# A change to a kernel

A Trainium2 kernel in Tile. Each change is traced through the code before it is run; then its result is given, and at the end why.

## The inputs

The reference program's inputs, by name, type and shape:

~~~text
x: float32 [8, 256, 32, 32]
L0_conv_g1: float32 [256]
L0_conv_b1: float32 [256]
L0_conv_wq: float32 [256, 256]
L0_conv_bq: float32 [256]
L0_conv_wk: float32 [256, 256]
L0_conv_bk: float32 [256]
L0_conv_wv: float32 [1024, 256]
L0_conv_bv: float32 [1024]
L0_conv_wp: float32 [256, 1024]
L0_conv_bp: float32 [256]
L0_conv_g2: float32 [256]
L0_conv_b2: float32 [256]
L0_conv_w1: float32 [1024, 256]
L0_conv_bb1: float32 [1024]
L0_conv_w2: float32 [256, 1024]
L0_conv_bb2: float32 [256]
L1_conv_w1: float32 [64, 256]
L1_conv_bn1_g: float32 [64]
L1_conv_bn1_b: float32 [64]
L1_conv_bn1_m: float32 [64]
L1_conv_bn1_v: float32 [64]
L1_conv_woff: float32 [27, 64, 3, 3]
L1_conv_boff: float32 [27]
L1_conv_w2: float32 [64, 64, 3, 3]
L1_conv_dcn_b: float32 [64]
L1_conv_bn2_g: float32 [64]
L1_conv_bn2_b: float32 [64]
L1_conv_bn2_m: float32 [64]
L1_conv_bn2_v: float32 [64]
L1_conv_w3: float32 [256, 64]
L1_conv_bn3_g: float32 [256]
L1_conv_bn3_b: float32 [256]
L1_conv_bn3_m: float32 [256]
L1_conv_bn3_v: float32 [256]
L2_conv_weights: float32 [256, 256, 3, 3]
L2_conv_gamma: float32 [256]
L2_conv_beta: float32 [256]
L3_conv_w_cv1: float32 [128, 256, 3, 3]
L3_conv_bn1_g: float32 [128]
L3_conv_bn1_b: float32 [128]
L3_conv_bn1_m: float32 [128]
L3_conv_bn1_v: float32 [128]
L3_conv_w_dw: float32 [128, 1, 3, 3]
L3_conv_b_dw: float32 [128]
L3_conv_ln_g: float32 [128]
L3_conv_ln_b: float32 [128]
L3_conv_w_inp: float32 [128, 128]
L3_conv_b_inp: float32 [128]
L3_conv_w_off: float32 [128, 72]
L3_conv_b_off: float32 [72]
L3_conv_w_msk: float32 [128, 36]
L3_conv_b_msk: float32 [36]
L3_conv_w_out: float32 [128, 256]
L3_conv_b_out: float32 [256]
L3_conv_bn2_g: float32 [256]
L3_conv_bn2_b: float32 [256]
L3_conv_bn2_m: float32 [256]
L3_conv_bn2_v: float32 [256]
~~~

## The kernel

This version passes the check below. Parts that the changes do not touch are left out, as marked.

~~~python
from contextlib import ExitStack
import concourse.bass as bass
import concourse.tile as tile
from concourse import mybir
from concourse.masks import make_identity
from concourse._compat import with_exitstack
F32 = mybir.dt.float32
BF16 = mybir.dt.bfloat16
I32 = mybir.dt.int32
I16 = mybir.dt.int16
AF = mybir.ActivationFunctionType
ALU = mybir.AluOpType
AX = mybir.AxisListType
PSUM = bass.MemoryType.PSUM
DRAM = bass.MemoryType.DRAM
P = 128
C = 256
H = W = 32
N = H * W
HALF = N // 2
NT = N // P
EPS = 1e-5
NH, KD, HD = 16, 16, 64
DH, HID = NH * HD, 1024
PW = W + 1
PF = 1152
NCH = PF // P
TR = PW * PW
CORNERS = [(0, 0), (0, 1), (1, 0), (1, 1)]
CB = 64
K2 = 9
G3, GC = 4, 32
GK = G3 * K2
VW = W + 2
VF = (H + 4) * VW + 4
SB = 10
SR = SB * 3 * G3
QP = N // 4
_COLS = [
    ("g1", 2), ("b1", 2), ("bq", 4), ("bk", 4), ("bp", 2), ("g2", 2), ("b2", 2), ("bb1", 8), ("bb2", 2),
    ("bn_g", 7), ("bn_b", 7), ("bn_m", 7), ("bn_v", 7),
    ("boff", 1), ("dcn_b", 1), ("gamma", 2), ("beta", 2),
    ("b_dw", 1), ("ln_g", 1), ("ln_b", 1), ("w_dw", 9), ("b_out", 2),
]
COL, NCOL = {}, 0
for _name, _n in _COLS:
    COL[_name] = NCOL
    NCOL += _n
BN_L1A, BN_L1B, BN_L1C, BN_L3A, BN_L3B = 0, 1, 2, 4, 5
def interior(flat, rows=H, row0=0):
    o = (row0 + 1) * PW
    return flat[:, o : o + rows * PW].rearrange("c (r w) -> c r w", w=PW)[:, :, 1 : W + 1]
def tap(flat, t, rows, row0):
    o = (row0 + t // 3) * PW + t % 3
    return flat[:, o : o + rows * PW].rearrange("c (r w) -> c r w", w=PW)[:, :, 0:W]
def window(flat, sx, sy, rows=H, row0=0):
    o = (row0 + sy) * VW + sx
    return flat[:, o : o + rows * VW].rearrange("c (r w) -> c r w", w=VW)[:, :, 0:W]
def pixels(ap):
# ... lines 60 to 76 stand in the diff
        n = 0
        while True:
            best = None
            for engine, ps in waiting.items():
                for p in ps:
                    start = max(busy.get(engine, 0.0), p["ready"])
                    for r in set(p["take"]):
                        k = p["take"].count(r)
                        start = max(start, sorted(self.free[r])[k - 1]) if len(self.free[r]) >= k else float("inf")
                    key = start, p["rank"]
                    if best is None or key < best[0]:
                        best = key, p
            if best is None:
                break
            (start, _), p = best
            assert start < float("inf")
# ... lines 93 to 99 stand in the diff
            for q in p["then"]:
                q["ready"] = max(q["ready"], end + p["lag"])
                q["left"] -= 1
                if not q["left"]:
                    waiting.setdefault(q["engine"], []).append(q)
            if emit and p["f"]:
                p["f"]()
            n += 1
        assert n == len(self.pieces)
        return max(busy.values())
@with_exitstack
def conv_seq_kernel(ctx: ExitStack, tc: tile.TileContext, d: dict, out: bass.AP):
    nc = tc.nc
    x_in = d["x"]
    B = x_in.shape[0]
    const = ctx.enter_context(tc.tile_pool(name="const", bufs=1))
    dram = ctx.enter_context(tc.tile_pool(name="dram", bufs=1, space=DRAM))
    x = const.tile([P, 2, B, N], F32, name="x")
    for b in range(B):
        nc.sync.dma_start(x[:, :, b, :], x_in[b].rearrange("(t p) h w -> p t (h w)", p=P))
    ident = const.tile([P, P], F32, name="ident")
    make_identity(nc, ident)
    eps = const.tile([P, 1], F32, name="eps")
    nc.vector.memset(eps, EPS)
    vec = const.tile([P, NCOL], F32, name="vec")
    nc.scalar.dma_start(vec, d["vec"])
    def col(name, i=0, n=1, p=P):
        o = COL[name] + i
        return vec[:p, o : o + n]
    bn_s = const.tile([P, 7], F32, name="bn_s")
    bn_t = const.tile([P, 7], F32, name="bn_t")
    nc.scalar.activation(bn_s, col("bn_v", 0, 7), AF.Sqrt, bias=eps)
    nc.vector.reciprocal(bn_s, bn_s)
    nc.vector.tensor_mul(bn_s, bn_s, col("bn_g", 0, 7))
    nc.vector.tensor_mul(bn_t, bn_s, col("bn_m", 0, 7))
    nc.vector.tensor_sub(bn_t, col("bn_b", 0, 7), bn_t)
    shift_dcn = const.tile([P, 1], F32, name="shift_dcn")
    nc.vector.tensor_mul(shift_dcn, bn_s[:, BN_L1B : BN_L1B + 1], col("dcn_b"))
    nc.vector.tensor_add(shift_dcn, shift_dcn, bn_t[:, BN_L1B : BN_L1B + 1])
    shift_out = const.tile([P, 2], F32, name="shift_out")
    nc.vector.tensor_mul(shift_out, bn_s[:, BN_L3B : BN_L3B + 2], col("b_out", 0, 2))
    nc.vector.tensor_add(shift_out, shift_out, bn_t[:, BN_L3B : BN_L3B + 2])
    stats = const.tile([P, 3, 2, B * 2, 6], F32, name="stats")
    mv = const.tile([P, 3, 2, 2], F32, name="mv")
    def batch_norm(i, gamma, beta, pre=None):
        for t in range(2):
            nc.vector.bn_aggr(mv[:, i, t, :], stats[:, i, t, :, :].rearrange("p n s -> p (n s)"))
        mean, var = mv[:, i, :, 0], mv[:, i, :, 1]
        s = const.tile([P, 2], F32, name=f"norm_s{i}")
        t_ = const.tile([P, 2], F32, name=f"norm_t{i}")
        if pre is not None:
            nc.vector.tensor_mul(var, var, pre)
            nc.vector.tensor_mul(var, var, pre)
            nc.vector.tensor_mul(mean, mean, pre)
        nc.scalar.activation(s, var, AF.Sqrt, bias=eps)
        nc.vector.reciprocal(s, s)
# ... lines 156 to 158 left out
        if pre is not None:
            nc.vector.tensor_mul(s, s, pre)
        return s, t_
    wide = const.tile([P, 2, HID], F32, name="wide")
    with ExitStack() as s0:
# ... lines 164 to 166 left out
        for dst, name in ((wq, "wqT"), (wk, "wkT")):
# ... lines 168 to 178 left out
        for dst, name in ((bq4, "bq"), (bk, "bk")):
# ... lines 180 to 202 left out
        sp = s0.enter_context(tc.tile_pool(name="a_s", bufs=2))
# ... lines 204 to 281 left out
            ps = ps_s.tile([P, HALF], F32, name="sc")
# ... lines 283 to 285 left out
        avs, sums = {}, {}
# ... lines 287 to 307 left out
        rows = {}
# ... lines 309 to 348 left out
        work = {}
# ... lines 350 to 395 left out
        with tc.manual_schedule(engines={mybir.EngineType.PE, mybir.EngineType.Activation, mybir.EngineType.DVE, mybir.EngineType.Pool}):
# ... lines 397 to 406 left out
    acc_d = dram.tile([B, P, 2, N], I16, name="acc_d")
    scaling = const.tile([P, 2], F32, name="scaling")
    with ExitStack() as s1_:
# ... lines 410 to 441 left out
        ws = w.tile([P, 2, 9, C], BF16, name="ws")
# ... lines 443 to 445 left out
        sb = s1_.enter_context(tc.tile_pool(name="b_sb", bufs=2))
        hp = s1_.enter_context(tc.tile_pool(name="b_h", bufs=10))
        one = s1_.enter_context(tc.tile_pool(name="b_one", bufs=1))
        gp = s1_.enter_context(tc.tile_pool(name="b_g", bufs=3))
        pm = s1_.enter_context(tc.tile_pool(name="b_pm", bufs=2, space=PSUM))
        po = s1_.enter_context(tc.tile_pool(name="b_po", bufs=1, space=PSUM))
        pl = s1_.enter_context(tc.tile_pool(name="b_pl", bufs=3, space=PSUM))
        pw = s1_.enter_context(tc.tile_pool(name="b_pw", bufs=1, space=PSUM))
        pc = s1_.enter_context(tc.tile_pool(name="b_pc", bufs=1, space=PSUM))
# ... lines 455 to 457 left out
        work = Order(y=2, pm=2, hid=10, po=1, pl=3, idx=2, wts=2, g=3, near=2, samp=2, pc=1, ac=2)
        T = {}
        def piece(key, engine, time, rank, after, f, *args, take=(), give=(), lag=Order.LAG):
            T[key] = work.add(engine, time, rank, [T[a] for a in after if a in T], lambda: f(*args), take, give, lag)
# ... lines 462 to 628 left out
                sts[b] = one.tile([P, 4, N], F32, name="st"), one.tile([P, HALF], F32, name="st8")
# ... lines 630 to 674 left out
        def convolve_copy(b, o, h):
            ac = sb.tile([P, HALF], I16, name="ac")
# ... lines 677 to 684 left out
        for b in range(B):
            r = 100 * b
            for h in range(2):
                piece(("y", b, h), "DVE", 1.1, r, [("y", b - 1 + h, 1 - h)], normed, b, h, take=["y"])
                for i in range(8):
                    k = b, h, i
                    last = [("h", b, h, i - 1)] if i else [("h", b, 0, 7)] if h else [("o", 0, 1, 1, 1)] if b == 1 else [("h", b - 1, 1, 7)]
# ... lines 692 to 694 left out
                for t in range(2):
                    for i in range(2):
                        after = [("c", b, h, j) for j in range(4 * i, 4 * i + 4)]
                        before = ("o", b, h, t, 0) if i else ("o", b, h, 0, 1) if t else ("o", b - 1 + h, 1 - h, 1, 1)
                        piece(
                            ("o", b, h, t, i), "PE", 3.5, r - 10, [*after, before], mlp_out, b, h, t, i,
                            take=[] if i else ["po"], give=["hid"] * 4 * t,
# ... lines 702 to 716 left out
            piece(("pc", b), "DVE", 5.5, r, [("pm", b)], places_cells, b, take=["idx", "wts"], give=["pl"])
            for t in range(NT):
                piece(("g", b, t), "POOL", 11.25, NT * b + t, [("pc", b), ("tw", b)], gather, b, t,
                      take=["g"], give=["idx"] if t == NT - 1 else [], lag=3.0)
                piece(("n", b, t), "ACT", 0.2, -300, [("pc", b)] + [("n", b - (t == 0), (t - 1) % NT)], near_weights, b, t, take=["near"])
                for i in range(2):
                    take = ["samp"] if t % 2 == i == 0 else []
                    give = ["g", "near"] + ["wts"] * (t == NT - 1) if i else []
                    after = [("s", b, t, 0)] if i else [("g", b, t), ("n", b, t), ("s", b - (t == 0), (t - 1) % NT, 1)]
                    piece(("s", b, t, i), "DVE", (3.7, 3.15)[i], -200, after, sample, b, t, i, take=take, give=give)
                if t % 2:
                    u = t // 2
                    for j in range(3):
                        give = ["samp"] if j == 2 else []
                        piece(("u", b, u, j), "PE", (1.1, 1.1, 0.6)[j], -400, [("s", b, t if j else t - 1, 1), ("u", b, u, j - 1)], turn, b, u, j, take=["pl"], give=give)
                        piece(("uc", b, u, j), "ACT", (0.6, 0.6, 0.36)[j], -400, [("u", b, u, j), ("k", b - 1)], turn_copy, b, u, j, give=["pl"])
            piece(("k", b), "PE", 5.4, -400, [("uc", b, u, j) for u in range(4) for j in range(3)], contract, b, take=["pl"])
            piece(("kr", b), "ACT", 0.8, -400, [("k", b), ("e", b - 1, 0), ("e", b - 1, 1)], contract_relu, b, give=["pl"])
            for t in range(2):
                piece(("e", b, t), "PE", 1.2, -400, [("kr", b)], expand, b, t, take=["pl"] * 2)
                piece(("ea", b, t), "DVE", 1.45, -300, [("e", b, t)], expand_add, b, t, give=["pl"] * 2)
                piece(("er", b, t), "ACT", 1.15, -300, [("ea", b, t)], expand_relu, b, t)
        for b in range(B):
            for t in range(2):
                piece(("x", b, t), "ACT", 1.05, -100, [("er", b, t)] + [("v", b - 2, o, h) for o, h in halves], sign, b, t)
            for o, h in halves:
                k = b, o, h
                piece(("v", *k), "PE", 3.9, 100 * b + 330, [("x", b, 0), ("x", b, 1), ("p", min(b + 4, B - 1))], convolve, *k, take=[("pc", "pl")[b == B - 1]])
                piece(("vs", *k), "DVE", 0.7, -500, [("v", *k)], convolve_stats, *k)
                piece(("vc", *k), "ACT", 0.6, -300, [("vs", *k)], convolve_copy, *k, take=["ac"], give=[("pc", "pl")[b == B - 1]])
                piece(("vd", *k), "SP", 0.4, 0, [("vc", *k)], lambda: None, give=["ac"])
        with tc.manual_schedule(engines={mybir.EngineType.PE, mybir.EngineType.Activation, mybir.EngineType.DVE, mybir.EngineType.Pool}):
            s2, t2 = batch_norm(1, col("g2", 0, 2), col("b2", 0, 2))
            work.run()
        s3, t3 = batch_norm(2, col("gamma", 0, 2), col("beta", 0, 2), pre=scaling)
    with ExitStack() as s3_:
        w = s3_.enter_context(tc.tile_pool(name="d_w", bufs=1))
        wc = w.tile([P, 2, 9, P], F32, name="wc")
        nc.sync.dma_start(wc, d["l3_wcv1"].rearrange("(t p) k o -> p t k o", p=P))
        winp = w.tile([P, P], F32, name="winp")
        nc.sync.dma_start(winp, d["l3_winp"])
        wout = w.tile([P, C], F32, name="wout")
        nc.sync.dma_start(wout, d["l3_wout"])
        binp = w.tile([P, 1], F32, name="binp")
        nc.sync.dma_start(binp, d["l3_binp"].unsqueeze(1))
        wom0 = w.tile([P, 3 * GK], F32, name="wom0")
        nc.sync.dma_start(wom0, d["l3_wom"])
        bom0 = w.tile([P, 3 * GK], F32, name="bom0")
        nc.sync.dma_start(bom0, d["l3_bom"].partition_broadcast(P))
        wom = w.tile([P, 3 * GK], F32, name="wom")
        bom = w.tile([P, 3 * GK], F32, name="bom")
        for src, dst in ((wom0, wom), (bom0, bom)):
            for i in range(2):
                nc.vector.tensor_copy(
                    dst[:, i * GK : (i + 1) * GK].rearrange("p (k g) -> p g k", g=G3),
                    src[:, i : 2 * GK : 2].rearrange("p (g k) -> p g k", k=K2),
                )
            nc.vector.tensor_copy(
                dst[:, 2 * GK :].rearrange("p (k g) -> p g k", g=G3), src[:, 2 * GK :].rearrange("p (g k) -> p g k", k=K2),
            )
        center = w.tile([P, P], F32, name="center")
        nc.vector.tensor_scalar_add(center, ident, -1.0 / P)
        mean_w = w.tile([P, 32], F32, name="mean_w")
        nc.vector.memset(mean_w, 1.0 / P)
        ones3 = w.tile([P, P], F32, name="ones3")
# ... lines 782 to 959 stand in the diff
        nc.tensor.transpose(ps[:1, :P], most, ident)
        far = const.tile([1, 1], F32, name="far")
        nc.vector.tensor_reduce(far, ps[:1, :P], AX.X, ALU.max)
        nc.vector.tensor_scalar(far, far, 1.0, None, ALU.is_gt)
        flag = const.tile([1, 1], I32, name="flag")
        nc.vector.tensor_copy(flag, far)
    with tc.If(nc.values_load(flag[0:1, 0:1]) > 0):
        with ExitStack() as s3_:
            w = s3_.enter_context(tc.tile_pool(name="d_w", bufs=1))
            wc = w.tile([P, 2, 9, P], F32, name="wc")
            nc.sync.dma_start(wc, d["l3_wcv1"].rearrange("(t p) k o -> p t k o", p=P))
            winp = w.tile([P, P], F32, name="winp")
            nc.sync.dma_start(winp, d["l3_winp"])
            wom = w.tile([P, 3 * GK], F32, name="wom")
            nc.sync.dma_start(wom, d["l3_wom"])
            wout = w.tile([P, C], F32, name="wout")
            nc.sync.dma_start(wout, d["l3_wout"])
            binp = w.tile([1, P], F32, name="binp")
            nc.sync.dma_start(binp, d["l3_binp"].unsqueeze(0))
            inside = w.tile([1, PF], F32, name="inside")
            nc.sync.dma_start(inside, d["inside"].unsqueeze(0))
            bom = w.tile([P, 3 * GK], F32, name="bom")
            nc.sync.dma_start(bom, d["l3_bom"].partition_broadcast(P))
            grid = w.tile([P, NT, GK, 2], F32, name="grid3")
            nc.sync.dma_start(grid, d["grid3"])
            first = w.tile([P, GK], F32, name="first")
            nc.sync.dma_start(first, d["first"].partition_broadcast(P))
            mean_w = w.tile([P, P], F32, name="mean_w")
            nc.vector.memset(mean_w, 1.0 / P)
            xpad = w.tile([P, 2, PF], F32, name="xpad")
            nc.gpsimd.memset(xpad, 0.0)
            h3s = [w.tile([P, PF], F32, name=f"h3_{i}") for i in range(2)]
            for t in h3s:
                nc.gpsimd.memset(t, 0.0)
            sb = s3_.enter_context(tc.tile_pool(name="d_sb", bufs=2))
            one = s3_.enter_context(tc.tile_pool(name="d_one", bufs=1))
            gp = s3_.enter_context(tc.tile_pool(name="d_g", bufs=6))
            pp = s3_.enter_context(tc.tile_pool(name="d_ps", bufs=8, space=PSUM))
            def bank3():
                return pp.tile([P, 512], F32, name="ps")
            def l3_front(b):
                for t in range(2):
                    nc.scalar.copy(interior(xpad[:, t, :]), pixels(x[:, t, b, :]))
                h3 = h3s[b % 2]
                for h in range(2):
                    ps = bank3()
                    n = 0
                    for t in range(2):
                        for k in range(9):
                            nc.tensor.matmul(
                                ps, wc[:, t, k, :], tap(xpad[:, t, :], k, H // 2, h * H // 2), start=n == 0, stop=n == 17,
                            )
                            n += 1
                    nc.scalar.activation(
                        interior(h3, H // 2, h * H // 2), pixels(ps), AF.Silu,
                        bias=bn_t[:, BN_L3A : BN_L3A + 1], scale=bn_s[:, BN_L3A : BN_L3A + 1],
                    )
                v = sb.tile([P, NCH, P], F32, name="v3")
                for c0 in range(0, NCH, 4):
                    c1_ = min(c0 + 4, NCH)
                    ps = bank3()
                    for ch in range(c0, c1_):
                        dst = ps[:, (ch - c0) * P : (ch - c0 + 1) * P]
# ... lines 1023 to 1025 left out
                table = dram.tile([G3 * TR, 4 * GC], F32, name=f"table3_{b}")
# ... lines 1027 to 1029 left out
                dw = one.tile([P, N], F32, name="dw")
                dwv = pixels(dw)
                nc.vector.tensor_scalar(dwv, tap(h3, 0, H, 0), col("w_dw", 0), col("b_dw"), ALU.mult, ALU.add)
                for k in range(1, 9):
                    nc.vector.scalar_tensor_tensor(dwv, tap(h3, k, H, 0), col("w_dw", k), dwv, ALU.mult, ALU.add)
                ge = one.tile([P, N], F32, name="ge")
                for h in range(2):
                    cols = slice(h * HALF, (h + 1) * HALF)
# ... lines 1038 to 1040 left out
                    sq = sb.tile([P, HALF], F32, name="sq")
# ... lines 1042 to 1048 left out
                om = one.tile([P, NT, 3 * GK], F32, name="om")
# ... lines 1050 to 1059 left out
                mask = one.tile([P, NT, GK], F32, name="mask")
                top = one.tile([P, NT, G3], F32, name="top")
# ... lines 1062 to 1099 left out
                    res = sb.tile([P, 2, HALF], F32, name="res")
# ... lines 1101 to 1126 left out
    def cols(a, n):
        p = np.zeros(n * P, f)
        p[: a.size] = a
        return p.reshape(n, P).T
# ... lines 1131 to 1143 left out
    row, column = pix // W, pix % W
# ... lines 1145 to 1180 left out
~~~

## The check

Each version is built for the chip and then run in the instruction-level simulator with its race detector on. The run must end, and the outputs must be finite and agree with the reference within bounds. A version can fail by a data race, a semaphore race, a deadlock, NaN or inf, wrong values, a read of memory that it has not written, or a refusal by the build. The simulator fills memory that was never written with NaN and refuses most reads of bytes that still belong to an earlier tile. Tile gives a tile its slot at its first write; tiles of one tag take their slots in the order in which the code first writes them, while other ready work may be reordered; a deadlock over slots is found when the kernel is built. The race detector takes semaphore waits and drains, with what follows from them, as order. Queue order serves between TensorE's matmuls and transposes, except in the row-tile case below; on another engine it does not order a compute instruction's write after an earlier compute instruction's read, whatever the distance. It also counts as data races, when nothing orders them, two engines on one PSUM bank and 32-partition quadrant, reads included; two matmuls from different row tiles of one tiling mode into one bank and quadrant; and two Pool instructions in which different Q7 cores both read or both write the same 16 partitions, the cores being counted from each operand's start partition. A wait on an engine's compute instruction covers its earlier compute instructions. Most reads of SBUF or PSUM bytes last written under another tensor's name are refused, padding included.

## Change 1, to the kernel above

~~~diff
--- before.py
+++ after.py
@@ -60,17 +60,21 @@
     return ap.rearrange("c (r w) -> c r w", w=W)
 class Order:
     LAG = 0.15
+    TABLE = 1.28
     def __init__(self, **rings):
         self.pieces, self.free = [], {r: [0.0] * n for r, n in rings.items()}
-    def add(self, engine, time, rank, after, f=None, take=(), give=(), lag=LAG):
-        p = dict(engine=engine, time=time, rank=rank, f=f, take=take, give=give, lag=lag, then=[], left=0, ready=0.0)
+    def add(self, engine, time, rank, after, f=None, take=(), give=(), lag=LAG, kind=None):
+        p = dict(
+            engine=engine, time=time, rank=rank, f=f, take=take, give=give, lag=lag, kind=kind,
+            then=[], left=0, ready=0.0,
+        )
         for q in after:
             q["then"].append(p)
             p["left"] += 1
         self.pieces.append(p)
         return p
     def run(self, emit=True):
-        busy, waiting = {}, {}
+        busy, waiting, table = {}, {}, None
         for p in self.pieces:
             if not p["left"]:
                 waiting.setdefault(p["engine"], []).append(p)
@@ -93,7 +97,11 @@
             waiting[p["engine"]].remove(p)
             for r in p["take"]:
                 self.free[r].remove(min(self.free[r]))
-            end = busy[p["engine"]] = start + p["time"]
+            end = start + p["time"]
+            if p["kind"]:
+                end += self.TABLE * (table != p["kind"])
+                table = p["kind"]
+            busy[p["engine"]] = end
             p["start"] = start
             for r in p["give"]:
                 self.free[r].append(end + self.LAG)
@@ -782,178 +790,332 @@
         nc.vector.memset(ones3, 1.0)
         identb = w.tile([P, P], BF16, name="identb")
         nc.vector.tensor_copy(identb, ident)
-        xpad = w.tile([P, 2, PF], F32, name="xpad")
-        nc.gpsimd.memset(xpad, 0.0)
-        h3s = [w.tile([P, PF], F32, name=f"h3_{i}") for i in range(2)]
+        xpads = [w.tile([P, PF], F32, name=f"xpad{t}") for t in range(2)]
+        h3s = [w.tile([P, PF], F32, name=f"h3_{i}") for i in range(3)]
         v3s = [w.tile([P, VF], F32, name=f"v3_{i}") for i in range(2)]
-        for t in h3s + v3s:
+        for t in xpads + h3s + v3s:
             nc.gpsimd.memset(t, 0.0)
         largest = w.tile([P, B], F32, name="largest")
-        sb = s3_.enter_context(tc.tile_pool(name="d_sb", bufs=2))
+        sel = w.tile([SR, SB, P], BF16, name="sel")
         one = s3_.enter_context(tc.tile_pool(name="d_one", bufs=1))
-        gp = s3_.enter_context(tc.tile_pool(name="d_g", bufs=4))
+        two = s3_.enter_context(tc.tile_pool(name="d_two", bufs=2))
+        lp = s3_.enter_context(tc.tile_pool(name="d_l", bufs=3))
+        gp = s3_.enter_context(tc.tile_pool(name="d_g", bufs=6))
         pp = s3_.enter_context(tc.tile_pool(name="d_ps", bufs=2, space=PSUM))
-        pw = s3_.enter_context(tc.tile_pool(name="d_pw", bufs=2, space=PSUM))
+        pc = s3_.enter_context(tc.tile_pool(name="d_pc", bufs=1, space=PSUM))
+        pd = s3_.enter_context(tc.tile_pool(name="d_pd", bufs=1, space=PSUM))
+        pw = s3_.enter_context(tc.tile_pool(name="d_pw", bufs=3, space=PSUM))
         pa = s3_.enter_context(tc.tile_pool(name="d_pa", bufs=1, space=PSUM))
         def bank3():
             return pp.tile([P, 512], F32, name="ps")
         group = w.tile([P, G3], F32, name="group")
         nc.vector.tensor_reduce(group, ident.rearrange("p (g c) -> p g c", c=GC), AX.X, ALU.add)
-        sel = w.tile([SR, SB, P], BF16, name="sel")
-        for s in range(SB):
-            spread = sb.tile([P, SB, 3, G3], F32, name="spread")
-            nc.vector.memset(spread, 0.0)
-            nc.vector.tensor_copy(spread[:, s], group.unsqueeze(1).to_broadcast([P, 3, G3]))
-            ps = bank3()
-            nc.tensor.transpose(ps[:SR, :P], spread.rearrange("p s q g -> p (s q g)"), ident)
-            nc.vector.tensor_copy(sel[:, s, :], ps[:SR, :P])
-        def front(b):
-            ac = sb.tile([P, 2, N], I16, name="ac")
-            nc.sync.dma_start(ac, acc_d[b])
+        by_pe = [range(1, 25, 4) if b < 4 else range(1, 25, 2) for b in range(B)]
+        by_pool = [[s for s in range(25) if s not in by_pe[b]] for b in range(B)]
+        work = Order(
+            port=1, ld=3, xp0=1, xp1=1, h3=3, v3=2, ln=1, wt=1, wT=2, pr=6, part=2, res=3, spread=2,
+            ps=2, pc=1, pd=1, pw=3, pa=1,
+        )
+        T, S = {}, {}
+        def piece(key, engine, time, rank, after, f, *args, take=(), give=(), lag=Order.LAG, kind=None, port=False):
+            if port:
+                take, give = [*take, "port"], [*give, "port"]
+            T[key] = work.add(engine, time, rank, [T[a] for a in after if a in T], lambda: f(*args), take, give, lag, kind)
+        def cols(h):
+            return slice(h * HALF, (h + 1) * HALF)
+        def spread_rows(s, i):
+            if i == 0:
+                S["spread", s] = lp.tile([P, SB, 3, G3], F32, name="spread", bufs=2)
+                nc.vector.memset(S["spread", s], 0.0)
+                nc.vector.tensor_copy(S["spread", s][:, s], group.unsqueeze(1).to_broadcast([P, 3, G3]))
+            elif i == 1:
+                S["sel", s] = bank3()
+                nc.tensor.transpose(S["sel", s][:SR, :P], S.pop(("spread", s)).rearrange("p s q g -> p (s q g)"), ident)
+            else:
+                nc.vector.tensor_copy(sel[:, s, :], S.pop(("sel", s))[:SR, :P])
+        def load(b, t):
+            S["ac", b, t] = lp.tile([P, N], I16, name="ac")
+            nc.sync.dma_start(S["ac", b, t], acc_d[b, :, t, :])
+        def normed3(b, t, h):
+            S["n", b, t, h] = bank3()
+            nc.scalar.activation(S["n", b, t, h], S["ac", b, t][:, cols(h)], AF.Identity, bias=t3[:, t : t + 1], scale=s3[:, t : t + 1])
+        def add_normed(b, t, h):
+            xs = x[:, t, b, cols(h)]
+            nc.vector.tensor_add(xs, S.pop(("n", b, t, h)), xs)
+        def border(b, t):
+            nc.scalar.copy(interior(xpads[t]), pixels(x[:, t, b, :]))
+        def convolve3(b, h, t, k):
+            if t == k == 0:
+                S["c", b, h] = pc.tile([P, HALF], F32, name="pc")
+            nc.tensor.matmul(
+                S["c", b, h], wc[:, t, k, :], tap(xpads[t], k, H // 2, h * H // 2), start=t == k == 0, stop=t == 1 and k == 8,
+            )
+        def silu(b, h):
+            nc.scalar.activation(
+                interior(h3s[b % 3], H // 2, h * H // 2), pixels(S.pop(("c", b, h))), AF.Silu,
+                bias=bn_t[:, BN_L3A : BN_L3A + 1], scale=bn_s[:, BN_L3A : BN_L3A + 1],
+            )
+        def values(b, h):
+            S["v", b, h] = bank3()
+            nc.tensor.matmul(S["v", b, h], winp, tap(h3s[b % 3], 4, H // 2, h * H // 2), start=True, stop=True)
+        def values_copy(b, h):
+            nc.scalar.activation(window(v3s[b % 2], 2, 2, H // 2, h * H // 2), pixels(S.pop(("v", b, h))), AF.Identity, bias=binp)
+        def depthwise(b, h, k):
+            v = tap(h3s[b % 3], k, H // 2, h * H // 2)
+            if k == 0:
+                S["d", b, h] = pd.tile([P, HALF], F32, name="pd")
+                nc.scalar.activation(pixels(S["d", b, h]), v, AF.Identity, bias=col("b_dw"), scale=col("w_dw", 0))
+            else:
+                dst = pixels(S["d", b, h] if k < 8 else wide[:, 0, cols(h)])
+                nc.vector.scalar_tensor_tensor(dst, v, col("w_dw", k), pixels(S["d", b, h]), ALU.mult, ALU.add)
+        def depthwise_part(b, h, j):
+            for k in range(1 + 2 * j, 3 + 2 * j):
+                depthwise(b, h, k)
+        def centered(b, h):
+            S["z", b, h] = bank3()
+            nc.tensor.matmul(S["z", b, h], center, wide[:, 0, cols(h)], start=True, stop=True)
+        def centered_copy(b, h, i):
+            if h == i == 0:
+                S["sq", b] = one.tile([P, N], F32, name="sq")
+            if i == 0:
+                nc.scalar.activation(S["sq", b][:, cols(h)], S["z", b, h], AF.Square)
+            else:
+                nc.scalar.copy(wide[:, 1, cols(h)], S.pop(("z", b, h)))
+        def variances(b):
+            S["var", b] = bank3()
+            for j in range(4):
+                nc.tensor.matmul(
+                    S["var", b][32 * j : 32 * j + 32, :QP], mean_w, S["sq", b][:, j * QP : (j + 1) * QP], start=True, stop=True,
+                )
+        def deviations(b):
+            S["rs", b] = one.tile([P, QP], F32, name="rs")
+            nc.scalar.activation(S["rs", b], S.pop(("var", b))[:, :QP], AF.Sqrt, bias=eps)
+        def inverse(b):
+            nc.vector.reciprocal(S["rs", b], S["rs", b])
+        def inverse_spread(b, h):
+            S["is", b, h] = bank3()
+            for j in range(2):
+                r = slice(32 * (2 * h + j), 32 * (2 * h + j) + 1)
+                nc.tensor.matmul(S["is", b, h][:, j * QP : (j + 1) * QP], ones3[r, :], S["rs", b][r, :], start=True, stop=True)
+        def scaled(b, h):
+            ce = wide[:, 1, cols(h)]
+            nc.vector.tensor_mul(ce, S.pop(("is", b, h)), ce)
+        def gelu(b, h):
+            nc.scalar.activation(wide[:, 0, cols(h)], wide[:, 1, cols(h)], AF.Gelu, bias=col("ln_b"), scale=col("ln_g"))
+        def offsets3(b, h):
+            S["o", b, h] = bank3()
+            for t in range(4):
+                nc.tensor.matmul(
+                    S["o", b, h][:, t * 108 : (t + 1) * 108], wide[:, 0, (4 * h + t) * P : (4 * h + t + 1) * P], wom, start=True, stop=True,
+                )
+        def offsets3_add(b, h):
+            if h == 0:
+                S["om", b] = one.tile([P, NT, 3 * GK], F32, name="om")
+            nc.vector.tensor_add(
+                S["om", b][:, 4 * h : 4 * h + 4, :], S.pop(("o", b, h))[:, :432].rearrange("p (t o) -> p t o", o=108),
+                bom.unsqueeze(1).to_broadcast([P, 4, 108]),
+            )
+        def hats(b, i):
+            off = S["om", b][:, :, : 2 * GK]
+            if i == 0:
+                S["hat", b] = one.tile([P, 3, NT, 2 * GK], F32, name="hat")
+            hat = S["hat", b]
+            if i == 0:
+                nc.scalar.activation(hat[:, 1], off, AF.Abs)
+            elif i == 1:
+                nc.scalar.activation(hat[:, 0], off, AF.Relu, scale=-1.0)
+            elif i == 2:
+                nc.scalar.activation(hat[:, 2], off, AF.Relu)
+            elif i == 3:
+                nc.vector.tensor_reduce(largest[:, b : b + 1], hat[:, 1].rearrange("p t o -> p (t o)"), AX.X, ALU.max)
+            else:
+                nc.vector.tensor_scalar(hat[:, 1], hat[:, 1], -1.0, 1.0, ALU.mult, ALU.add)
+        def masks(b, i):
+            mt = S["om", b][:, :, 2 * GK :].rearrange("p t (k g) -> p t k g", g=G3)
+            if i == 0:
+                S["top", b] = one.tile([P, NT, G3], F32, name="top")
+                S["mask", b] = one.tile([P, NT, GK], F32, name="mask")
+            top, mask = S["top", b], S["mask", b]
+            mk = mask.rearrange("p t (k g) -> p t k g", g=G3)
+            tb = top.unsqueeze(2).to_broadcast([P, NT, K2, G3])
+            if i == 0:
+                nc.vector.tensor_reduce(top, mt.rearrange("p t k g -> p t g k"), AX.X, ALU.max)
+            elif i == 1:
+                nc.vector.tensor_sub(mk, mt, tb)
+            elif i == 2:
+                nc.scalar.activation(mask, mask, AF.Exp)
+            elif i == 3:
+                nc.vector.tensor_reduce(top, mk.rearrange("p t k g -> p t g k"), AX.X, ALU.add)
+                nc.vector.reciprocal(top, top)
+            else:
+                nc.vector.tensor_mul(mk, mk, tb)
+        def weights(b, i, j):
+            on = nc.gpsimd if b else nc.vector
+            if i < 0:
+                S["ws", b] = one.tile([P, NT, 5, 5 * G3], F32, name="ws")
+                nc.gpsimd.memset(S["ws", b], 0.0)
+                S["mx", b] = one.tile([P, 3, NT, GK], F32, name="mx")
+                return
+            hat = S["hat", b]
+            if j < 0:
+                on.tensor_mul(S["mx", b][:, i], hat[:, i, :, :GK], S["mask", b])
+            elif j == 0:
+                S["pt", b, i] = one.tile([P, 3, NT, GK], F32, name="pt")
+                on.tensor_mul(S["pt", b, i], hat[:, :, :, GK:], S["mx", b][:, i].unsqueeze(1).to_broadcast([P, 3, NT, GK]))
+            else:
+                win = S["ws", b][:, :, i : i + 3, (j - 1) * G3 : (j + 2) * G3]
+                on.tensor_add(win, win, S["pt", b, i][:, j - 1].rearrange("p t (a c) -> p t a c", a=3))
+        def parts(b, i, rest):
+            if i == rest == 0:
+                S["parts", b] = one.tile([P, NT, 25, 3, G3], BF16, name="parts")
+            wv_ = S["ws", b].rearrange("p t a (c g) -> p t (a c) g", g=G3)
+            part = S["parts", b][:, :, :, i, :]
+            if rest:
+                nc.vector.tensor_sub(wv_, wv_, part)
+            else:
+                nc.scalar.copy(part, wv_)
+        def rows(i):
+            return SR if i < 2 else 300 - 2 * SR
+        def turned3(b, i):
+            S["t", b, i] = pp.tile([P, N], BF16, name="ps")
+            pf = S["parts", b].rearrange("p t s q g -> p t (s q g)")
+            for t in range(NT):
+                nc.tensor.transpose(S["t", b, i][: rows(i), t * P : (t + 1) * P], pf[:, t, i * SR : i * SR + rows(i)], identb)
+        def turned3_copy(b, i):
+            if i == 0:
+                S["wT", b] = two.tile([SR, 3, N], BF16, name="wT")
+            nc.scalar.copy(S["wT", b][: rows(i), i, :], S.pop(("t", b, i))[: rows(i), :])
+        def shift_weights(b, h, s):
+            i, r = divmod(s, SB)
+            S["pw", b, h, s] = pw.tile([P, HALF], F32, name="pw")
+            nc.tensor.matmul(S["pw", b, h, s], sel[: rows(i), r, :], S["wT", b][: rows(i), i, cols(h)], start=True, stop=True)
+        def product(b, h, s):
+            S["pr", b, h, s] = gp.tile([P, HALF], F32, name="pr")
+            v = window(v3s[b % 2], s // 5, s % 5, H // 2, h * H // 2)
+            nc.vector.tensor_mul(pixels(S["pr", b, h, s]), pixels(S.pop(("pw", b, h, s))), v)
+        def add_pe(b, h, s):
+            on_pe = by_pe[b]
+            if s == on_pe[0]:
+                S["acc", b, h] = pa.tile([P, HALF], F32, name="pa")
+            nc.tensor.matmul(S["acc", b, h], ident, S.pop(("pr", b, h, s)), start=s == on_pe[0], stop=s == on_pe[-1])
+        def add_pool(b, h, n):
+            on_pool = by_pool[b]
+            if n == 1:
+                S["part", b, h] = two.tile([P, HALF], F32, name="part")
+                nc.gpsimd.tensor_add(S["part", b, h], S.pop(("pr", b, h, on_pool[0])), S.pop(("pr", b, h, on_pool[1])))
+            else:
+                nc.gpsimd.tensor_add(S["part", b, h], S["part", b, h], S.pop(("pr", b, h, on_pool[n])))
+        def add_both(b, h):
+            nc.vector.tensor_add(S["part", b, h], S.pop(("acc", b, h)), S["part", b, h])
+        def outward(b, h, t):
+            S["out", b, h, t] = bank3()
+            nc.tensor.matmul(S["out", b, h, t], wout[:, t * P : (t + 1) * P], S["part", b, h], start=True, stop=True)
+        def outward_silu(b, h, t):
+            S["res", b, h, t] = lp.tile([P, HALF], F32, name="res")
+            i = BN_L3B + t
+            nc.scalar.activation(
+                S["res", b, h, t], S.pop(("out", b, h, t)), AF.Silu, bias=shift_out[:, t : t + 1], scale=bn_s[:, i : i + 1],
+            )
+        def add_input(b, h, t):
+            nc.gpsimd.tensor_add(S["res", b, h, t], S["res", b, h, t], x[:, t, b, cols(h)])
+        def store(b, h, t):
+            nc.sync.dma_start(out[b].rearrange("(t p) h w -> p t (h w)", p=P)[:, t, cols(h)], S.pop(("res", b, h, t)))
+        for i in range(SB):
+            piece(("sel", i, 0), "DVE", 0.4, 60, [], spread_rows, i, 0, take=["spread"])
+            piece(("sel", i, 1), "PE", 0.25, 60, [("sel", i, 0)], spread_rows, i, 1, take=["ps"], give=["spread"])
+            piece(("sel", i, 2), "DVE", 0.25, 60, [("sel", i, 1)], spread_rows, i, 2, give=["ps"])
+        for b in range(B):
+            r = 100 * b
             for t in range(2):
-                xs = x[:, t, b, :]
-                nc.vector.scalar_tensor_tensor(xs, ac[:, t, :], s3[:, t : t + 1], xs, ALU.mult, ALU.add)
-                nc.vector.tensor_scalar_add(xs, xs, t3[:, t : t + 1])
-                nc.scalar.copy(interior(xpad[:, t, :]), pixels(xs))
-            h3, v3 = h3s[b % 2], v3s[b % 2]
+                piece(("ld", b, t), "SP", 0.5, r, [], load, b, t, take=["ld"], lag=5.0)
+                for h in range(2):
+                    piece(("n", b, t, h), "ACT", 0.75, r, [("ld", b, t)], normed3, b, t, h, take=["ps"], give=["ld"] * h)
+                    piece(("a", b, t, h), "DVE", 0.68, r, [("n", b, t, h)], add_normed, b, t, h, give=["ps"])
+                piece(("xp", b, t), "ACT", 1.08, r, [("a", b, t, 0), ("a", b, t, 1)], border, b, t, take=[f"xp{t}"])
+            last = ("c", b - 1, 1, 1, 8)
             for h in range(2):
-                ps = bank3()
-                n = 0
                 for t in range(2):
                     for k in range(9):
-                        nc.tensor.matmul(
-                            ps, wc[:, t, k, :], tap(xpad[:, t, :], k, H // 2, h * H // 2), start=n == 0, stop=n == 17,
-                        )
-                        n += 1
-                nc.scalar.activation(
-                    interior(h3, H // 2, h * H // 2), pixels(ps), AF.Silu,
-                    bias=bn_t[:, BN_L3A : BN_L3A + 1], scale=bn_s[:, BN_L3A : BN_L3A + 1],
-                )
+                        c = b, h, t, k
+                        take = ["pc"] if t == k == 0 else []
+                        give = [f"xp{t}"] if h == 1 and k == 8 else []
+                        piece(("c", *c), "PE", 0.86, r + 100, [("xp", b, t), last], convolve3, *c, take=take, give=give)
+                        last = "c", *c
+                piece(("si", b, h), "ACT", 0.78, r, [last], silu, b, h, take=["h3"] * (1 - h), give=["pc"], kind="silu")
             for h in range(2):
-                ps = bank3()
-                nc.tensor.matmul(ps, winp, tap(h3, 4, H // 2, h * H // 2), start=True, stop=True)
-                nc.scalar.activation(window(v3, 2, 2, H // 2, h * H // 2), pixels(ps), AF.Identity, bias=binp)
-            dw = wide[:, 0, :]
-            dwv = pixels(dw)
-            nc.vector.tensor_scalar(dwv, tap(h3, 0, H, 0), col("w_dw", 0), col("b_dw"), ALU.mult, ALU.add)
-            for k in range(1, 9):
-                nc.vector.scalar_tensor_tensor(dwv, tap(h3, k, H, 0), col("w_dw", k), dwv, ALU.mult, ALU.add)
-            ce = wide[:, 1, :]
-            sq = one.tile([P, N], F32, name="sq")
+                piece(("v", b, h), "PE", 0.86, r, [("si", b, 0), ("si", b, 1), ("v", b, h - 1)], values, b, h, take=["ps"] + ["v3"] * (1 - h))
+                piece(("vc", b, h), "ACT", 0.69, r, [("v", b, h)], values_copy, b, h, give=["ps"])
+                piece(("d", b, h, -1), "ACT", 0.72, r, [("si", b, 0), ("si", b, 1)], depthwise, b, h, 0, take=["pd"])
+                for j in range(4):
+                    give = (["pd"] + ["h3"] * h) if j == 3 else []
+                    piece(("d", b, h, j), "DVE", 1.44, r, [("d", b, h, j - 1)], depthwise_part, b, h, j, take=["ln"] if h == 0 and j == 3 else [], give=give)
             for h in range(2):
-                cols = slice(h * HALF, (h + 1) * HALF)
-                ps = bank3()
-                nc.tensor.matmul(ps, center, dw[:, cols], start=True, stop=True)
-                nc.scalar.copy(ce[:, cols], ps)
-                nc.scalar.activation(sq[:, cols], ps, AF.Square)
-            ps = bank3()
-            for j in range(4):
-                nc.tensor.matmul(ps[32 * j : 32 * j + 32, :QP], mean_w, sq[:, j * QP : (j + 1) * QP], start=True, stop=True)
-            rs = one.tile([P, QP], F32, name="rs")
-            nc.scalar.activation(rs, ps[:, :QP], AF.Sqrt, bias=eps)
-            nc.vector.reciprocal(rs, rs)
-            for j in range(4):
-                ps = bank3()
-                nc.tensor.matmul(ps[:, :QP], ones3[32 * j : 32 * j + 1, :], rs[32 * j : 32 * j + 1, :], start=True, stop=True)
-                cols = slice(j * QP, (j + 1) * QP)
-                nc.vector.tensor_mul(ce[:, cols], ps[:, :QP], ce[:, cols])
-            ge = dw
-            nc.scalar.activation(ge, ce, AF.Gelu, bias=col("ln_b"), scale=col("ln_g"))
-            om = one.tile([P, NT, 3 * GK], F32, name="om")
+                piece(("z", b, h), "PE", 0.86, r, [("d", b, h, 3), ("z", b, h - 1)], centered, b, h, take=["ps"])
+                piece(("zs", b, h), "ACT", 0.62, r, [("z", b, h), ("zs", b, h - 1)], centered_copy, b, h, 0)
+                piece(("zc", b, h), "ACT", 0.6, r, [("zs", b, h)], centered_copy, b, h, 1, give=["ps"])
+            piece(("var", b), "PE", 0.8, r, [("zs", b, 0), ("zs", b, 1)], variances, b, take=["ps"])
+            piece(("dev", b), "ACT", 0.48, r, [("var", b)], deviations, b, give=["ps"], kind="sqrt")
+            piece(("inv", b), "DVE", 1.74, r, [("dev", b)], inverse, b)
             for h in range(2):
-                ps = bank3()
-                for t in range(4):
-                    nc.tensor.matmul(
-                        ps[:, t * 108 : (t + 1) * 108], ge[:, (4 * h + t) * P : (4 * h + t + 1) * P], wom, start=True, stop=True,
+                piece(("is", b, h), "PE", 0.86, r, [("inv", b)], inverse_spread, b, h, take=["ps"])
+                piece(("sc", b, h), "DVE", 0.68, r, [("is", b, h), ("zc", b, h)], scaled, b, h, give=["ps"])
+                piece(("ge", b, h), "ACT", 0.68, r, [("sc", b, h)], gelu, b, h, kind="gelu")
+                piece(("o", b, h), "PE", 1.1, r, [("ge", b, h), ("o", b, h - 1)], offsets3, b, h, take=["ps"] + ["wt"] * (1 - h), give=["ln"] * h)
+                piece(("oa", b, h), "DVE", 0.6, r, [("o", b, h), ("oa", b, h - 1)], offsets3_add, b, h, give=["ps"])
+            om = [("oa", b, 0), ("oa", b, 1)]
+            piece(("ms", b, 0), "DVE", 0.7, r, om, masks, b, 0)
+            piece(("ms", b, 1), "DVE", 0.45, r, [("ms", b, 0)], masks, b, 1, port=True)
+            piece(("ms", b, 2), "ACT", 0.44, r, [("ms", b, 1)], masks, b, 2, kind="exp")
+            piece(("ms", b, 3), "DVE", 1.0, r, [("ms", b, 2)], masks, b, 3)
+            piece(("ms", b, 4), "DVE", 0.45, r, [("ms", b, 3)], masks, b, 4, port=True)
+            for i in range(3):
+                piece(("ha", b, i), "ACT", 0.67, r, om + [("ha", b, i - 1)], hats, b, i)
+            piece(("ha", b, 3), "DVE", 0.72, r + 90, [("ha", b, 0)], hats, b, 3)
+            piece(("ha", b, 4), "DVE", 0.54, r, [("ha", b, 3)], hats, b, 4)
+            piece(("w", b, -1), "POOL", 0.9, r, om, weights, b, -1, 0)
+            ready = [("ms", b, 4), ("w", b, -1)] + [("ha", b, i) for i in (1, 2, 4)]
+            last = []
+            for i in range(3):
+                for j in range(-1, 4):
+                    time = (0.75, 2.1, 0.75, 0.75, 0.75)[j + 1] if b else (0.4, 1.06, 0.47, 0.47, 0.47)[j + 1]
+                    piece(("w", b, i, j), "POOL" if b else "DVE", time, r, ready + last, weights, b, i, j, port=True)
+                    last = [("w", b, i, j)]
+            for i in range(3):
+                piece(("p", b, i, 0), "ACT", 0.86, r, last, parts, b, i, 0)
+                last = [("p", b, i, 0)]
+                if i < 2:
+                    piece(("p", b, i, 1), "DVE", 1.0, r, last, parts, b, i, 1, port=True)
+                    last = [("p", b, i, 1)]
+            for i in range(3):
+                piece(("t", b, i), "PE", 1.0, r, last + [("t", b, i - 1)], turned3, b, i, take=["ps"], give=["wt"] if i == 2 else [])
+                piece(("tc", b, i), "ACT", 1.0, r, [("t", b, i), ("tc", b, i - 1)], turned3_copy, b, i, take=["wT"] if i == 0 else [], give=["ps"])
+            r = 100 * b + 150
+            for h in range(2):
+                k = b, h
+                for s in range(25):
+                    last = s == 24 and h == 1
+                    before = ("g", *k, s - 1) if s else ("g", b, 0, 24) if h else ("g", b - 1, 1, 24)
+                    after = [("tc", b, s // SB), before] + ([("sel", s % SB, 2)] if b == h == 0 else [])
+                    piece(("g", *k, s), "PE", 0.25, r, after, shift_weights, *k, s, take=["pw"], give=["wT"] if last else [])
+                    piece(("pr", *k, s), "DVE", 0.68, r, [("g", *k, s), ("vc", b, 0), ("vc", b, 1)], product, *k, s, take=["pr"], give=["pw"] + ["v3"] * last)
+                on_pe, on_pool = by_pe[b], by_pool[b]
+                for s in on_pe:
+                    after = [("pr", *k, s)] + ([("ap", *k, s - on_pe.step)] if s > on_pe[0] else [])
+                    piece(("ap", *k, s), "PE", 0.86, r, after, add_pe, *k, s, take=["pa"] if s == on_pe[0] else [], give=["pr"])
+                for n in range(1, len(on_pool)):
+                    after = [("pr", *k, on_pool[n])] + [("pr", *k, on_pool[0]) if n == 1 else ("ao", *k, n - 1)]
+                    piece(
+                        ("ao", *k, n), "POOL", 1.25, r, after, add_pool, *k, n,
+                        take=["part"] if n == 1 else [], give=["pr"] * (1 + (n == 1)), port=True,
                     )
-                nc.vector.tensor_add(
-                    om[:, 4 * h : 4 * h + 4, :], ps[:, :432].rearrange("p (t o) -> p t o", o=108),
-                    bom.unsqueeze(1).to_broadcast([P, 4, 108]),
-                )
-            off = om[:, :, : 2 * GK]
-            hat = one.tile([P, 3, NT, 2 * GK], F32, name="hat")
-            nc.scalar.activation(hat[:, 0], off, AF.Relu, scale=-1.0)
-            nc.scalar.activation(hat[:, 2], off, AF.Relu)
-            nc.scalar.activation(hat[:, 1], off, AF.Abs)
-            nc.vector.tensor_reduce(largest[:, b : b + 1], hat[:, 1].rearrange("p t o -> p (t o)"), AX.X, ALU.max)
-            nc.vector.tensor_scalar(hat[:, 1], hat[:, 1], -1.0, 1.0, ALU.mult, ALU.add)
-            mt = om[:, :, 2 * GK :].rearrange("p t (k g) -> p t k g", g=G3)
-            top = one.tile([P, NT, G3], F32, name="top")
-            mask = one.tile([P, NT, GK], F32, name="mask")
-            mk = mask.rearrange("p t (k g) -> p t k g", g=G3)
-            tb = top.unsqueeze(2).to_broadcast([P, NT, K2, G3])
-            nc.vector.tensor_reduce(top, mt.rearrange("p t k g -> p t g k"), AX.X, ALU.max)
-            nc.vector.tensor_sub(mk, mt, tb)
-            nc.scalar.activation(mask, mask, AF.Exp)
-            nc.vector.tensor_reduce(top, mk.rearrange("p t k g -> p t g k"), AX.X, ALU.add)
-            nc.vector.reciprocal(top, top)
-            nc.vector.tensor_mul(mk, mk, tb)
-            ws = one.tile([P, NT, 5, 5 * G3], F32, name="ws")
-            nc.vector.memset(ws, 0.0)
-            mx = one.tile([P, 3, NT, GK], F32, name="mx")
-            nc.vector.tensor_mul(mx, hat[:, :, :, :GK], mask.unsqueeze(1).to_broadcast([P, 3, NT, GK]))
-            for i in range(3):
-                pt = one.tile([P, 3, NT, GK], F32, name="pt", bufs=2)
-                nc.vector.tensor_mul(pt, hat[:, :, :, GK:], mx[:, i].unsqueeze(1).to_broadcast([P, 3, NT, GK]))
-                for j in range(3):
-                    win = ws[:, :, i : i + 3, j * G3 : (j + 3) * G3]
-                    nc.vector.tensor_add(win, win, pt[:, j].rearrange("p t (a c) -> p t a c", a=3))
-            parts = one.tile([P, NT, 25, 3, G3], BF16, name="parts")
-            wv_ = ws.rearrange("p t a (c g) -> p t (a c) g", g=G3)
-            for i in range(3):
-                nc.scalar.copy(parts[:, :, :, i, :], wv_)
-                if i < 2:
-                    nc.vector.tensor_sub(wv_, wv_, parts[:, :, :, i, :])
-            wT = sb.tile([SR, 3, N], BF16, name="wT")
-            pf = parts.rearrange("p t s q g -> p t (s q g)")
-            for i in range(3):
-                r = SR if i < 2 else 300 - 2 * SR
-                ps = pp.tile([P, N], BF16, name="ps")
-                for t in range(NT):
-                    nc.tensor.transpose(ps[:r, t * P : (t + 1) * P], pf[:, t, i * SR : i * SR + r], identb)
-                nc.scalar.copy(wT[:r, i, :], ps[:r, :])
-            return v3, wT
-        def back(b, v3, wT):
-            acc = pa.tile([P, N], F32, name="acc")
-            part = sb.tile([P, N], F32, name="part")
-            on_pe = [s for s in range(25) if s % 5 in (1, 3)]
-            on_pool = [s for s in range(25) if s not in on_pe]
-            held = None
-            for s in range(25):
-                i, r = divmod(s, SB)
-                k = SR if i < 2 else 300 - 2 * SR
-                ps = pw.tile([P, N], F32, name="pw")
-                for h in range(2):
-                    cols = slice(h * HALF, (h + 1) * HALF)
-                    nc.tensor.matmul(ps[:, cols], sel[:k, r, :], wT[:k, i, cols], start=True, stop=True)
-                pr = gp.tile([P, N], F32, name="pr")
-                nc.vector.tensor_mul(pixels(pr), pixels(ps), window(v3, s // 5, s % 5))
-                if s in on_pe:
-                    for h in range(2):
-                        cols = slice(h * HALF, (h + 1) * HALF)
-                        nc.tensor.matmul(acc[:, cols], ident, pr[:, cols], start=s == on_pe[0], stop=s == on_pe[-1])
-                elif s == on_pool[0]:
-                    held = pr
-                elif s == on_pool[1]:
-                    nc.gpsimd.tensor_add(part, held, pr)
-                else:
-                    nc.gpsimd.tensor_add(part, part, pr)
-            nc.vector.tensor_add(part, acc, part)
-            for h in range(2):
-                cols = slice(h * HALF, (h + 1) * HALF)
-                res = sb.tile([P, 2, HALF], F32, name="res")
+                piece(("ab", *k), "DVE", 0.68, r - 100, [("ap", *k, on_pe[-1]), ("ao", *k, len(on_pool) - 1)], add_both, *k, give=["pa"])
                 for t in range(2):
-                    ps = bank3()
-                    nc.tensor.matmul(ps, wout[:, t * P : (t + 1) * P], part[:, cols], start=True, stop=True)
-                    i = BN_L3B + t
-                    nc.scalar.activation(res[:, t, :], ps, AF.Silu, bias=shift_out[:, t : t + 1], scale=bn_s[:, i : i + 1])
-                nc.gpsimd.tensor_add(res, res, x[:, :, b, cols])
-                nc.sync.dma_start(out[b].rearrange("(t p) h w -> p t (h w)", p=P)[:, :, cols], res)
-        ahead = front(0)
-        for b in range(B):
-            nxt = front(b + 1) if b + 1 < B else None
-            back(b, *ahead)
-            ahead = nxt
+                    piece(("ow", *k, t), "PE", 0.86, r - 100, [("ab", *k)], outward, *k, t, take=["ps"], give=["part"] * t)
+                    piece(("os", *k, t), "ACT", 0.78, r - 50, [("ow", *k, t)], outward_silu, *k, t, take=["res"], give=["ps"], kind="silu")
+                    piece(("oi", *k, t), "POOL", 1.25, r - 100, [("os", *k, t)], add_input, *k, t, port=True)
+                    piece(("st", *k, t), "SP", 0.5, r, [("oi", *k, t)], store, *k, t, give=["res"])
+        with tc.manual_schedule(engines={mybir.EngineType.PE, mybir.EngineType.Activation, mybir.EngineType.DVE, mybir.EngineType.Pool}):
+            work.run()
         most = w.tile([P, 1], F32, name="most")
         nc.vector.tensor_reduce(most, largest, AX.X, ALU.max)
         ps = bank3()
~~~

### Trace

1. Hunks in order.
- `Order`: adds `TABLE` and `kind`, and `end` grows by 1.28 when the table changes.
- Setup: `xpads` are two tiles, `h3s` becomes three, and `sel` moves. Pools are now `one`, `two`, `lp` (3), `gp` (6), and PSUM `pp` 2, `pc` 1, `pd` 1, `pw` 3, `pa` 1.
- `front` and `back` are replaced by piece functions, the rings of `Order`, the piece list, and `work.run()` under `manual_schedule`.
- Work moves to half images of 512 columns. The accumulators `acc`, `part` and `pr` halve. The inverse deviations are spread two quarters per bank.

2. `Order.run`. Each pick takes the smallest `start`. Successors start no earlier than the `end` of what they follow, and a ring slot comes back at `end + LAG`. Adding `TABLE` only makes `end` later, so emission stays monotone. A take is therefore emitted after the give that feeds it.

3. PSUM space. `[P, 512]` F32 is 2048 bytes, one bank, and `pp.tile([P, N], BF16)` is 1024 × 2 = 2048 bytes, also one. The total is 2+1+1+3+1 = 8 banks, exactly all of them. SBUF: `pr` goes from 4 × 4 KiB to 6 × 2 KiB, `part` from 8 to 4 KiB and `res` from 8 to 6 KiB. The third `h3` adds 4.5 KiB. Growth is small.

4. Do the `ps` holders always drain? `n` gives through `a`, `v` through `vc`, `z` through `zc`, `is` through `sc`, and `o` through `oa`. The awkward one is `("tc", b, 0)`, which takes `wT` while `t(b,0)` and `t(b,1)` may hold both `ps` slots. `wT` comes back at `g(b-2,1,24)`, which can depend on `part`, freed by `ow`, which takes `ps`. A cycle would need `t(b)` to run while two `part` tiles of images b-3 and b-2 are still held. `ow` ranks at 100(b-2)+50 and `t` at 100b, so the times disfavour it. It remains a small possibility, and it would surface at `assert start < float("inf")`.

5. Is `wide` guarded? `d(b,0,3)` takes `ln`, and `o(b,1)` gives it. `d(b,1,3)` takes no `ln`, yet it writes `wide[:, 0, cols(1)]`. Its chain starts at `d(b,1,-1)` with `take=["pd"]`, and the only `pd` slot is given by `d(b,0,3)`. So half 1 follows the `ln` take, since `d(b,0,-1)` stands first in the list and wins the tie for `pd`. `z` reads column block 0 before `ge` overwrites it, through `sc`, `is`, `inv`, `dev`, `var`, `zs`. Guarded.

6. `h3` reuse: `si(b+3,0)` needs `give=["pd"] + ["h3"]` from `d(b,1,3)`, but `values(b, h)` reads the same tile and gives nothing. If `v(b)` were held by `v3` until `pr(b-2,1,24)`, `si(b+3)` could be emitted first and change its data. Three more images of convolution cost 3 × 36 × 0.86 = 93 on PE, besides the shifts and additions. The two-image lag of `v3` should end sooner. Unlikely, though no line forbids it.

7. Single-buffer tiles `om`, `hat`, `mask`, `mx`, `pt`, `ws` and `parts`: `o(b,0)` takes `wt`, which `t(b-1,2)` gives. All readers of the earlier image precede that through `ready`, the `w` chain, the `p` chain and `t`. `ha(b,3)` precedes `ha(b,4)`, which is in `ready`. Closed by `ready = [("ms", b, 4), ("w", b, -1)] + ...`.

8. Accumulation by hand, b=0: `by_pe` = 1,5,9,13,17,21, with start at 1 and stop at 21. `on_pool` has 19 entries: n=1 pops s=0 and s=2, n=18 pops s=24. For b=4, `by_pe` has 12 entries, 1 to 23, and 13 remain. Each `pr` is popped once. `ab` waits for both chains. `pa` holds one group in its own bank, and `ident` supplies 128 rows, so successive additions share one row tile.

9. `variances`: four matmuls write `S["var", b][32 * j : 32 * j + 32, :QP]` in one bank. Each contracts 128 partitions with M=32, so these are column tiles in different quadrants. The Trainium skill's TensorE page places column tiles by the output's start partition, and its PSUM page lets different column tiles access one bank together. No conflict here.

10. `inverse_spread` has the opposite shape:
`S["is", b, h] = bank3()` once, then for j in 0, 1
`r = slice(32 * (2 * h + j), 32 * (2 * h + j) + 1)` and
`nc.tensor.matmul(S["is", b, h][:, j * QP : (j + 1) * QP], ones3[r, :], S["rs", b][r, :], ...)`.
For h=0, j=0 the operands sit at partition 0 and the output is columns 0–255, all 128 partitions. For j=1 the operands sit at partition 32 and the output is columns 256–511, again all 128. For h=1 the rows are 64 and 96. Each contracts K=1, so the matmul occupies one 32-row tile of the array. Thus j=0 is row tile 0 and j=1 is row tile 32, in one tiling mode.
Bytes 0–1023 and 1024–2047 are the same 2 KiB bank, in all four quadrants.

11. Does anything order the two? They are consecutive on PE, within one piece, with no consumer between them: `sc` reads only after both. Queue order does not serve across row tiles. "PSUM — Partial Sum Buffer" in the Trainium skill says two TensorE writes from different row tiles of one tiling mode into one bank and quadrant collide, and disjoint columns do not help. It measured an error from 4 fp32 columns up, and here there are 256. Tile's dependency tracking leaves two TensorE instructions to queue order, and its notes name just this exception. The removed loop ran `ps = bank3()` inside `for j in range(4)`, so neighbouring row tiles wrote different banks, and reuse of a bank went through the Vector read that released it. The new code drops that separation.

12. Remaining: `normed3` reads I16 and writes F32 to PSUM, legal for ScalarE. `depthwise` has one PSUM input per Vector instruction. `gpsimd` operands are all SBUF. `add_normed` takes one PSUM and one SBUF input. The `v3s` and `xpads` borders are zeroed by `for t in xpads + h3s + v3s`. The `sel` rows are awaited by the first half through `("sel", s % SB, 2)`.

13. Weighing: the row-tile pair of step 10 occurs for every b and h on every schedule, starting at image 0, h=0. The ring deadlock of step 4 and the `h3` reuse of step 6 depend on modelled times and look improbable. The forecast is a data race reported on the `is` bank between the matmuls from row tiles 0 and 32.

Verdict before the run: it fails with a data race (chance of passing: 5 in 100).

### Result

The version failed with a data race.

~~~text
PsumBankConflict: PSUM bank conflict (core 0): PE WRITE(ps_27650) and the earlier PE WRITE(ps_27650) both use PSUM bank 1, partitions 0-31, and nothing orders them: the earlier instruction is PE instruction #9797 and engine PE is only synchronized with PE instructions through #9792. PSUM collision: two Tensor Engine matmuls from different row tiles (stationary operands at SBUF partitions 0 and 32, tiling mode 32x128) write the same PSUM bank quadrant (partitions 0-127 and 0-127) without ordering. The PE array runs different row tiles of one tiling mode concurrently; on trn2 this is NRT error 1004 (PSUM_COLLISION) at 4 or more fp32 columns per matmul and silently wrong sums at 1-2 columns.
Prior Instruction I-27651 :  PE Matmult wait:S[DVE_49]>=4591 out=[dt.float32@ps_27650_set:[[512, 128], [1, 256]]] in=[dt.float32@rs_27644_set:[[256, 1], [1, 256]], dt.float32@ones3_27305_set:[[128, 1], [1, 128]]] start_tensor_calc=True stop_tensor_calc=True tile_size=(32, 128) tile_position=(0, 0) 
Current Instruction I-27652 :  PE Matmult out=[dt.float32@ps_27650_set+256:[[512, 128], [1, 256]]] in=[dt.float32@rs_27644_set+8192:[[256, 1], [1, 256]], dt.float32@ones3_27305_set+4096:[[128, 1], [1, 128]]] start_tensor_calc=True stop_tensor_calc=True tile_size=(32, 128) tile_position=(32, 0)  update:S[PE_49]+=2
~~~

## Trying a fix

Step 10 found it: I-27651 and I-27652 are `inverse_spread`'s j=0 and j=1, row tiles 0 and 32, both in `ps_27650`, bank 1. Each half's deviations must lie in one quadrant, letting one 512-column matmul fill the bank; two banks would burden the `ps` ring.

~~~diff
--- before.py
+++ after.py
@@ -884,18 +884,17 @@
         def variances(b):
             S["var", b] = bank3()
-            for j in range(4):
+            for h in range(2):
                 nc.tensor.matmul(
-                    S["var", b][32 * j : 32 * j + 32, :QP], mean_w, S["sq", b][:, j * QP : (j + 1) * QP], start=True, stop=True,
+                    S["var", b][32 * h : 32 * h + 32, :], mean_w, S["sq", b][:, cols(h)], start=True, stop=True,
                 )
         def deviations(b):
-            S["rs", b] = one.tile([P, QP], F32, name="rs")
-            nc.scalar.activation(S["rs", b], S.pop(("var", b))[:, :QP], AF.Sqrt, bias=eps)
+            S["rs", b] = one.tile([64, HALF], F32, name="rs")
+            nc.scalar.activation(S["rs", b], S.pop(("var", b))[:64, :], AF.Sqrt, bias=eps[:64, :])
         def inverse(b):
             nc.vector.reciprocal(S["rs", b], S["rs", b])
         def inverse_spread(b, h):
             S["is", b, h] = bank3()
-            for j in range(2):
-                r = slice(32 * (2 * h + j), 32 * (2 * h + j) + 1)
-                nc.tensor.matmul(S["is", b, h][:, j * QP : (j + 1) * QP], ones3[r, :], S["rs", b][r, :], start=True, stop=True)
+            r = slice(32 * h, 32 * h + 1)
+            nc.tensor.matmul(S["is", b, h], ones3[r, :], S["rs", b][r, :], start=True, stop=True)
         def scaled(b, h):
             ce = wide[:, 1, cols(h)]
~~~

Each `is` bank now gets one matmul from row tile 0 or 32; its next user waits for `scaled`. `variances` fills 64 partitions, and only those are read. `rs` grows from 1 to 2 KiB per partition. Pieces, takes and modelled times stay, so the emitted order that already built stays too, though the times of `var`, `dev` and `inv` are now rough. The `h3` reuse of step 6 could still give wrong values later. Chance of passing: 80 in 100.

The patched version passed the check.

The run confirms that no conflict remains on the `is` bank; the patched version was not run on a chip. The patch cures the fault: one matmul writes the whole bank. "must lie in one quadrant" is too strong, as a bank for each j would also do. It gives up the four-quadrant layout: `Sqrt` and the reciprocal take 512 columns on 64 partitions, and `rs` takes 1 KiB more per partition.

## Why change 1 failed

The deciding rule stands both in the message and on the Trainium skill's PSUM page: different row tiles of one tiling mode may not write one bank and quadrant unordered, disjoint columns included. A chip would meet the fault too: the matmuls are wide enough for the page's error 1004.

The trace in hindsight. Steps 10 and 11 decided it, and the run bore them out. One figure in step 6 is too large: `si(b+3,0)` needs only the first half of image b+3, so after `si(b,1)` it waits for 36 + 36 + 18 = 90 convolution pieces, about 77 on PE, not three whole images and 93. Step 4's `A cycle would need` is too narrow. The products of image b-2 also wait for `vc`, and so for `v(b-2)`, which takes `ps`; if `t(b,0)` and `t(b,1)` held both slots before `v(b-2)` got one, `g(b-2,1,24)` could not come, whatever `part` tiles are held. Step 3's `Growth is small` does not follow from its figures: the tiles that it names shrink by 5.5 KiB per partition in all. The verdict did not rest on these points.

Change 1 reached its run, so the assert of step 4 held. The patched version has the same piece list, times and rings, and `Order.run` is deterministic, so a ring deadlock does not occur there either. The lines behind step 6's `h3` reuse are unchanged too: the check met no wrong values, and a different set of piece times was not run. The verdict did not rest on left-out lines.

To carry over. Where matmuls of one tiling mode write one PSUM bank and quadrant, compare the start partitions of their operands: different row tiles need an ordering between them beyond queue order, even for disjoint columns.
